# A change to a kernel

A Trainium2 kernel in raw Bass. Each change is traced through the code before it is run; then its result is given, and at the end why.

## The inputs

From the reference program:

~~~python
kernel_name = 'mk_decoder_postln_d1_seqx_r8_c9b5de'
~~~

The reference program's inputs, by name, type and shape:

~~~text
x: float32 [2, 512, 128]
ctx_1024: float32 [2, 32, 128]
L0_attn_Wq: float32 [128, 128]
L0_attn_bq: float32 [128]
L0_attn_Wk: float32 [128, 128]
L0_attn_bk: float32 [128]
L0_attn_Wv: float32 [128, 128]
L0_attn_bv: float32 [128]
L0_attn_Wo: float32 [128, 128]
L0_attn_bo: float32 [128]
L0_attn_rel_key: float32 [256, 8]
L0_xattn_ln_g: float32 [128]
L0_xattn_ln_b: float32 [128]
L0_xattn_Wq: float32 [128, 1024]
L0_xattn_Wkv: float32 [128, 2048]
L0_xattn_Wm: float32 [128, 1024]
L0_xattn_Wo: float32 [1024, 128]
L0_xattn_bo: float32 [128]
L0_ffn_wg: float32 [128, 8]
L0_ffn_W: float32 [8, 128, 128]
L0_ffn_b: float32 [8, 128]
~~~

## The kernel

This version passes the check below. Parts that the changes do not touch are left out, as marked.

~~~python
from contextlib import ExitStack
import concourse.bass as bass
from concourse import mybir
from concourse.alu_op_type import AluOpType as ALU
F32 = mybir.dt.float32
BF16 = mybir.dt.bfloat16
ACT = mybir.ActivationFunctionType
AX = mybir.AxisListType
P = 128
NB, S, E = 2, 512, 128
T = S // P
EPS = 1e-5
NEG = -1e30
H, HD, REL = 16, 8, 256
QI = P // H
GI = 32
GT = GI // QI
G = S // GI
WIN = S - QI
TW = WIN + GI
SCALE_A = HD ** -0.5
def chunks(g):
    return -(-GI * (g + 1) // P)
TR0 = [sum(chunks(k) for k in range(g)) for g in range(G + 1)]
NTR = TR0[G]
assert NTR % 4 == 0
XD, M = 64, 32
NP = 8
KEYS = S + M
KH = KEYS // 2
NU = NP * T
SCALE_B = XD ** -0.5
NE, CAP = 8, NB * S // 8
EXPERT_BANKS = (0, 2, 6)
TT = NB * T
PREP_1 = (1, 3, 5, 7)
WO_0, LN_0, APPLY_0, LN_1, APPLY_1, XN_0 = 17, 18, 20, 21, 23, 24
PIECES_0 = (25, 26, 27, 28)
LNS = ((0, "attention"), (0, "inner"), (1, "attention"), (1, "inner"), (0, "memories"), (1, "memories"))
LN_BEGIN, LN = 2 * T + 1, 3 * T + 1
N_LOADS_A, N_LOADS_B = 8, 9
def decoder_layer(nc, x, ctx, wq, bq, wk, bk, wv, bv, wo, bo, rel, ln_g, ln_b, xwq, xwkv, xwm, xwo, xbo,
                  wg, we, be, out):
    with ExitStack() as stack:
        def sb(name, shape, dt=F32):
            return stack.enter_context(nc.sbuf_tensor(name, shape, dt))
        def sem(name):
            return stack.enter_context(nc.semaphore(name))
# ... lines 49 to 51 left out
        before = sb("before", [P, P], BF16)
# ... lines 53 to 90 left out
        x2 = sb("x2", [P, TT, E])
        w_pair = [sb(f"w_pair{k}", [P, 4, P]) for k in range(2)]
        xnT = [sb(f"xnT{b}", [P, S]) for b in range(NB)]
        q_pair = [sb(f"q_pair{k}", [P, S]) for k in range(2)]
        k_head = [[sb(f"k_head{k}{h}", [P, KEYS]) for h in range(2)] for k in range(2)]
        v_pair = [sb(f"v_pair{k}", [P, T, P]) for k in range(2)]
        vm_pair = [sb(f"vm_pair{k}", [M, P]) for k in range(2)]
        prob_b = [sb(f"prob_b{h}", [P, KEYS]) for h in range(2)]
        stat_b = sb("stat_b", [P, 3, 2])
        probT_b = [sb(f"probT_b{h}", [P, T, P]) for h in range(2)]
        probTm = sb("probTm", [M, 2, P])
        outT_b = sb("outT_b", [P, NP, S])
        x2T = sb("x2T", [P, TT * P])
        lg = sb("lg", [P, TT, NE])
# ... lines 105 to 112 left out
        q_scratch = nc.dram_tensor("q_scratch", (NB, P, S), F32, kind="Internal").ap()
        bank = stack.enter_context(nc.psum_tensor("bank", [P, 8, 512], F32))
# ... lines 115 to 117 left out
        g_const, v_set, pe_set, a_set = sem("g_const"), sem("v_set"), sem("pe_set"), sem("a_set")
# ... lines 119 to 125 left out
        pe_pj, a_pj, v_pj = sem("pe_proj"), sem("a_proj"), sem("v_proj")
        pe_sb, v_maxb, a_expb, v_rcb, v_nb, g_nb = sem("pe_scores_b"), sem("v_max_b"), sem("a_exp_b"), sem("v_recip_b"), sem("v_norm_b"), sem("g_norm_b")
        pe_trb, v_evb, v_evm, a_evb, pe_pvb, a_ob = sem("pe_transposed_b"), sem("v_evac_b"), sem("v_evac_mem"), sem("a_evac_b"), sem("pe_pv_b"), sem("a_out_b")
# ... lines 129 to 135 left out
        def stand_alone(eng, name):
            eng.sem_inc(passed[name])
        block = stack.enter_context(nc.Block())
        @block.sync
        def _(sp):
# ... lines 141 to 156 left out
            def load_pair(p, k):
                for j, src in enumerate((xwq[:, bass.ds(p * P, P)], xwkv[:, bass.ds(p * P, P)],
                                         xwkv[:, bass.ds(p * P + NP * P, P)], xwm[:, bass.ds(p * P, P)])):
                    sp.dma_start(w_pair[k][:, j, :], src).then_inc(ld_pair[k], 16)
            load_pair(0, 0)
            load_pair(1, 1)
            for b in range(NB):
                with sp.Fori(1 - b, NP // 2) as r:
                    for k in range(2):
                        sp.wait_ge(pe_pj, r * 8 + (b * 4 * NP + 4 * (k - 1)))
                        load_pair(r * 2 + k, k)
            for n in range(TT // 4):
# ... lines 169 to 172 left out
        def _(pool):
            def masked(out, base, mult, pattern, op, fill, n):
                pool.wait_ge(g_const, n)
                pool.affine_select(out=out, in_=out, compare_op=op, fill=fill, base=base, pattern=pattern,
                                   channel_multiplier=mult).then_inc(g_const, 1)
            pool.memset(ident[:], 0.0).then_inc(g_const, 1)
            masked(ident[:], 0, 1, [[-1, P]], ALU.not_equal, 1.0, 1)
            pool.memset(head_mask[:], 1.0).then_inc(g_const, 1)
            masked(head_mask[:], 0, 1, [[-HD, H]], ALU.is_ge, 0.0, 3)
            masked(head_mask[:], HD - 1, -1, [[HD, H]], ALU.is_ge, 0.0, 4)
            pool.memset(toep[:], 0.0).then_inc(g_const, 1)
            masked(toep[:], WIN - QI * HD, 1, [[-1, TW]], ALU.is_ge, NEG, 6)
            for k in range(2):
                pool.memset(q_pos[k][:], 0.0).then_inc(g_const, 1)
            pool.memset(ones_row[:], 1.0).then_inc(g_const, 1)
            for k in range(2):
                masked(q_pos[k][:].rearrange("p (t i) h -> p t i h", i=QI), -QI * HD, 1,
                       [[0, GT], [-1, QI], [0, H]], ALU.not_equal, 1.0, 9)
            pool.memset(power[:], -0.5).then_inc(g_const, 1)
            pool.memset(ones_bf[:], 1.0).then_inc(g_const, 1)
            pool.memset(before[:], 1.0).then_inc(g_const, 1)
            masked(before[:], -1, -1, [[1, P]], ALU.is_ge, 0.0, 15)
            pool.iota(rank[:], [[-1, NE]], base=NE, channel_multiplier=0, allow_small_or_imprecise_dtypes=True).then_inc(g_const, 1)
            def build(gg):
                k, b, g = gg % 2, gg // G, gg % G
                if g == 0:
                    pool.wait_ge(a_prep, b + 1)
                if gg >= 2:
                    pool.wait_ge(pe_sa, GT * (gg - 1))
                cols = qT[b][:, GI * g:GI * (g + 1)].unsqueeze(2).broadcast_to([P, GI, H])
                pool.tensor_tensor(q_heads[k][:], cols, head_mask[:].unsqueeze(1).broadcast_to([P, GI, H]),
                                   ALU.mult).then_inc(g_build, 1)
                if g == 0:
                    pool.wait_ge(sc_r, 16 * QI * (b + 1))
                if b > 0:
                    pool.wait_ge(g_build, 2 * gg + 1)
                n = QI * HD
                part = slice(n * b, n * (b + 1))
                rep = q_rep[part, :, GI * g:GI * (g + 1)].rearrange("p h (t i) -> p t i h", i=QI)
                pick = head_mask[part, QI * b:QI * (b + 1)].unsqueeze(1).unsqueeze(3).broadcast_to([n, GT, QI, H])
                pool.tensor_tensor(q_pos[k][0:n].rearrange("p (t i) h -> p t i h", i=QI), rep, pick,
                                   ALU.mult).then_inc(g_build, 1)
                if b > 0:
                    pool.wait_ge(g_build, 2 * gg + 2)
            def rsqrt(n):
                pool.wait_ge(v_ln, LN * n + LN_BEGIN)
                pool.tensor_tensor(rstd[:, 0:T], var_eps[:, 0:T], power[:, 0:T], ALU.pow).then_inc(g_pow, 1)
            def normalise(u):
                pool.wait_ge(v_rcb, u * 2 + 2)
                stand_alone(pool, "pool")
                pool.tensor_scalar(prob_b[1][:], prob_b[1][:], stat_b[:, 2, 1:2], 1.0, ALU.mult,
                                   ALU.mult).then_inc(g_nb, 1)
            for gg in range(NB * G):
                if gg == LN_0 + 3:
                    rsqrt(0)
                if gg == LN_1 + 3:
                    rsqrt(1)
                build(gg)
            for u in range(3):
                normalise(u)
                if u:
                    rsqrt(u + 1)
            with pool.Fori(3, NU + 2) as u:
                normalise(u)
            rsqrt(4)
            with pool.Fori(NU + 2, NB * NU) as u:
                normalise(u)
            rsqrt(5)
            pool.wait_ge(v_lnf, 2 * TT + 1)
            pool.tensor_tensor(rstd[:], var_eps[:], power[:], ALU.pow).then_inc(g_powf, 1)
        @block.scalar
        def _(act):
            def copy(out, in_, done):
                act.activation(out, in_, ACT.Copy).then_inc(done, 1)
            act.dma_start(wo_sb[:], wo).then_inc(ld_b, 16)
            act.dma_start(xwo_sb[:], xwo.rearrange("(c p) n -> p c n", p=P)).then_inc(ld_b, 16)
# ... lines 249 to 257 left out
            copy(rel_ext[:, REL:2 * REL], r_cols, a_set)
            act.activation(rel_ext[:, 0:REL], r_cols[:, 0:1].broadcast_to([HD, REL]), ACT.Copy).then_inc(a_set, 1)
            rest = TW + QI - 2 * REL
            act.activation(rel_ext[:, 2 * REL:], r_cols[:, REL - 1:REL].broadcast_to([HD, rest]), ACT.Copy).then_inc(a_set, 1)
            act.wait_ge(a_set, 3)
            act.wait_ge(g_const, 10)
# ... lines 264 to 270 left out
            def prep_q(b, n):
                act.wait_ge(pe_prep, 4 * b + 2)
                act.activation(qT[b][:], bank[:, n, :], ACT.Identity, bias=bcols[:, 4:5],
                               scale=SCALE_A).then_inc(a_prep, 1)
            def xn_evac(b):
                act.wait_ge(pe_xn, b + 1)
                act.activation(xnT[b][:], bank[:, 7, :], ACT.Identity, bias=bcols[:, 3:4],
                               scale=bcols[:, 2:3]).then_inc(a_xn, 1)
            def exp_a(gg, t):
                act.wait_ge(v_maxa, GT * gg + t + 1)
                n = GI * (gg % G + 1)
                act.activation(prob_a[gg % 2][:, t, 0:n], bank[:, t, 0:n], ACT.Exp,
                               bias=stat_a[:, 0, gg % 2, t:t + 1], scale=1.0,
                               accum_out=stat_a[:, 1, gg % 2, t:t + 1]).then_inc(a_expa, 1)
            def piece(pg, k, j):
                if j == 3:
                    return
                act.wait_ge(pe_pj, pg * 4 + (j + 1))
                if j == 0:
                    act.activation(q_pair[k][:], bank[:, 7, :], ACT.Copy, scale=SCALE_B).then_inc(a_pj, 1)
                if j == 1:
                    copy(k_head[k][0][0:XD, 0:S], bank[0:XD, 7, :], a_pj)
                if j == 2:
                    for h in range(2):
                        part = slice(XD * h, XD * (h + 1))
                        copy(k_head[k][h][part, S:KEYS], bank[part, 7, 0:M], a_pj)
                    copy(vm_pair[k][:], bank[0:M, 7, P:2 * P], a_pj)
            def exp_b(u, h):
                act.wait_ge(v_maxb, u * 2 + (h + 1))
                act.activation(prob_b[h][:].rearrange("p (c n) -> p c n", c=2), bank[:, 2 * h:2 * h + 2, 0:KH],
                               ACT.Exp, bias=stat_b[:, 0, h:h + 1], scale=1.0,
                               accum_out=stat_b[:, 1, h:h + 1]).then_inc(a_expb, 1)
            act.wait_ge(v_set, 1)
            prep_q(0, 4)
            for t in range(GT):
                exp_a(0, t)
            for gg in range(NB * G):
# ... lines 308 to 312 left out
                if gg in PIECES_0:
                    piece(0, 0, PIECES_0.index(gg))
                if gg + 1 < NB * G:
                    exp_a(gg + 1, 0)
                for t in range(GT):
                    if gg + 1 < NB * G and t < GT - 1:
                        exp_a(gg + 1, t + 1)
                    if gg == NB * G - 1 and t < 2:
                        exp_b(0, t)
                    n = gg // G * NTR + TR0[gg % G] + t
                    if t < chunks(gg % G) and n % 2 == 1:
                        rows_n = min(P, GI * (gg % G + 1) - P * t)
                        act.wait_ge(pe_tra, n + 1)
                        copy(probT_a[0:rows_n, t, :], bank[0:rows_n, 5, :], a_eva)
            def unit(pg, k, it, slot=None):
                u = pg * 4 + it
                last = slot == NB * NU - 1
                if not last:
                    exp_b(u + 1, 0)
                act.wait_ge(pe_trb, u * 2 + 2)
                copy(probT_b[1][:], bank[:, 5, :].rearrange("p (c n) -> p c n", n=P), a_evb)
                if not last:
                    exp_b(u + 1, 1)
                if slot == 3:
                    xn_evac(1)
                act.wait_ge(pe_pvb, u + 1)
                p = slot // T % NP if slot is not None else pg - pg_row[0]
                copy(outT_b[:, bass.ds(p, 1), it * P:(it + 1) * P], bank[:, 6, 0:P].unsqueeze(1), a_ob)
                if slot is None or slot < NB * NU - T:
                    piece(pg + 1, 1 - k, it)
            pg_row = [0]
            for b in range(NB):
# ... lines 345 to 360 left out
        def _(pe):
            def transpose_to(out, in_, k=P):
                return pe.transpose(out, in_, ident[0:k, 0:k])
            def add_bias(n, row):
                return pe.matmul(bank[:, n, :], ones_row[:], rows[:, row, :].unsqueeze(1).broadcast_to([1, T, E]),
                                 start=False, stop=True, skip_group_check=True)
# ... lines 367 to 371 left out
            def setup_rest():
                pe.wait_ge(ld_b, 16 * N_LOADS_B)
                for c in range(2):
                    for e in range(4):
                        last = transpose_to(bank[:, 1 + c, e * E:(e + 1) * E], we_sb[:, 4 * c + e, :])
                    last.then_inc(pe_set, 1)
                transpose_to(bank[:, 3, 0:NB * M], ctx_sb[:], NB * M).then_inc(pe_set, 1)
            setup_rest()
            pe.wait_ge(v_set, 6)
            pe.wait_ge(a_set, 6)
            def prep_x(b):
                pe.wait_ge(ld_x[b], 16)
                for t in range(T):
                    last = transpose_to(bank[:, 7, t * P:(t + 1) * P], x_sb[b][:, t, :])
                last.then_inc(pe_prep, 1)
            def prep(b, j, n):
                if j < 2:
                    pe.matmul(bank[:, n, :], wqkv[:, j, :], xT[:], start=True, stop=True).then_inc(pe_prep, 1)
                else:
                    for t in range(T):
                        pe.matmul(bank[:, n, t * E:(t + 1) * E], xT[:, t * P:(t + 1) * P], wqkv[:, 2, :],
                                  start=(t == 0), stop=False, skip_group_check=True)
                    add_bias(n, 0).then_inc(pe_prep, 1)
            def scores_a(gg, t):
# ... lines 396 to 408 left out
                pe.matmul(bank[:, t, 0:n], q_pos[gg % 2][:, tile, :], toep[:, first:first + n],
                          start=False, stop=True).then_inc(pe_sa, 1)
            def evacuated(n):
                pe.wait_ge((v_eva, a_eva)[n % 2], n // 2 + 1)
# ... lines 413 to 442 left out
            def wo_a(b):
                pe.wait_ge(v_oa, 2 * G * (b + 1))
                for t in range(T):
                    pe.matmul(bank[:, 7, t * E:(t + 1) * E], outT_a[b][:, t * P:(t + 1) * P], wo_sb[:],
                              start=(t == 0), stop=False, skip_group_check=True)
                add_bias(7, 1).then_inc(pe_wo, 1)
            def xn_transposes(b):
                pe.wait_ge(v_ln, LN * (2 * b + 2))
                for t in range(T):
                    last = transpose_to(bank[:, 7, t * P:(t + 1) * P], x1n[:, t, :])
                last.then_inc(pe_xn, 1)
            def piece(pg, k, row, j):
                first = isinstance(pg, int) and pg == 0
                if j == 0:
                    if not first:
                        pe.wait_ge(v_pj, pg * 2)
                    pe.wait_ge(ld_pair[k], pg * 32 + (2 - k) * 32)
                    pe.matmul(bank[:, 7, :], w_pair[k][:, 0, :], xnT[row][:], start=True, stop=True).then_inc(pe_pj, 1)
                if j == 1:
                    pe.wait_ge(a_pj, pg * 5 + 1)
                    pe.matmul(bank[:, 7, :], w_pair[k][:, 1, :], xnT[row][:], start=True, stop=True).then_inc(pe_pj, 1)
                if j == 2:
                    memories = ctxT[:, row * M:(row + 1) * M]
                    pe.wait_ge(a_pj, pg * 5 + 2)
                    pe.wait_ge(v_pj, pg * 2 + 1)
                    pe.matmul(bank[:, 7, 0:M], w_pair[k][:, 3, :], memories, start=True, stop=True)
                    pe.matmul(bank[0:M, 7, P:2 * P], memories, w_pair[k][:, 3, :], start=True,
                              stop=True).then_inc(pe_pj, 1)
                if j == 3:
                    pe.wait_ge(a_pj, pg * 5 + 5)
                    for t in range(T):
                        last = pe.matmul(bank[:, 7, t * P:(t + 1) * P], xnT[row][:, t * P:(t + 1) * P],
                                         w_pair[k][:, 2, :], start=True, stop=True)
                    last.then_inc(pe_pj, 1)
            def scores_b(pg, k, it, h):
                if it == 0 and h == 0:
                    pe.wait_ge(a_pj, pg * 5 + 5)
                    pe.wait_ge(v_pj, pg * 2 + 1)
                for c in range(2):
                    last = pe.matmul(bank[:, 2 * h + c, 0:KH], q_pair[k][:, it * P:(it + 1) * P],
                                     k_head[k][h][:, c * KH:(c + 1) * KH], start=True, stop=True)
                last.then_inc(pe_sb, 1)
            pe.wait_ge(v_set, 6)
            pe.wait_ge(a_set, 6)
            prep_x(0)
            pe.wait_ge(v_prep, 1)
# ... lines 489 to 528 left out
            def wo_b(pairs, tiles):
                for p in pairs:
                    for t in tiles:
                        pe.matmul(bank[:, 7, t * E:(t + 1) * E], outT_b[:, p, t * P:(t + 1) * P],
                                  xwo_sb[:, p, :], start=(p == 0 and t == 0), stop=False, skip_group_check=True)
            def unit(pg, k, row, it, slot=None):
                u = pg * 4 + it
                for h in range(2):
                    if slot == 0 and h == 0:
                        evacuated(NB * NTR - 2)
                        evacuated(NB * NTR - 1)
                        pe.wait_ge(v_oa, 2 * NB * G)
                    pe.wait_ge((v_nb, g_nb)[h], u + 1)
                    if h == 0 and slot != 0:
                        pe.wait_ge(a_ob, u)
                    stand_alone(pe, "pe")
                    for c in range(T):
                        transpose_to(bank[:, 4 + h, c * P:(c + 1) * P], prob_b[h][:, c * P:(c + 1) * P])
                    transpose_to(bank[0:M, 6, h * P:(h + 1) * P], prob_b[h][:, S:KEYS]).then_inc(pe_trb, 1)
                    if it < T - 1:
                        scores_b(pg, k, it + 1, h)
                    elif slot != NB * NU - 1:
                        scores_b(pg + 1, 1 - k, 0, h)
                    if slot == 0 and h == 0:
                        pe.wait_ge(v_pj, 2)
                        wo_a(1)
                    if slot == NU and h == 0:
                        pe.wait_ge(v_pj, NP * 2 + 2)
                        wo_b(range(NP), range(T))
                        add_bias(7, 2).then_inc(pe_wob, 1)
                if slot == 0:
                    pe.wait_ge(v_za, 2)
                if slot == 3:
                    pe.wait_ge(a_pj, 10)
                    xn_transposes(1)
                    pe.wait_ge(a_xn, 2)
                if slot == NU:
                    pe.wait_ge(v_zb, 1)
                if slot is None or slot < NB * NU - T:
                    piece(pg + 1, 1 - k, (slot + T) // NU if slot is not None else row, it)
                elif it > 0:
                    wo_b(range(NP - 1), (it - 1, ))
                pe.wait_ge(v_evb, u + 1)
                pe.wait_ge(v_evm, u + 1)
                pe.wait_ge(a_evb, u + 1)
                if it == 0:
                    pe.wait_ge(v_pj, pg * 2 + 2)
                for c in range(T + 1):
                    for h in range(2):
                        half = slice(XD * h, XD * (h + 1))
                        if c < T:
                            vals, probs = v_pair[k][:, c, half], probT_b[h][:, c, :]
                        else:
                            vals, probs = vm_pair[k][:, half], probTm[:, h, :]
                        last = pe.matmul(bank[half, 6, 0:P], vals, probs, start=(c == 0), stop=(c == T),
                                         tile_position=(0, XD * h))
                last.then_inc(pe_pvb, 1)
            for b in range(NB):
                for it in range(T):
                    unit(b * NP, 0, b, it, b * NU + it)
                with pe.Fori(0, NP // 2 - 1) as r:
                    for k in (1, 0):
                        for it in range(T):
# ... lines 592 to 594 left out
            wo_b(range(NP - 1), (T - 1, ))
            pe.wait_ge(a_ob, NB * NU)
            wo_b((NP - 1, ), range(T))
            add_bias(7, 2).then_inc(pe_wob, 1)
# ... lines 599 to 614 left out
            pe.matmul(bank[:, 3, 0:TT * NE], before[:], chosen_bf[:].rearrange("p t e -> p (t e)"),
                      start=False, stop=True, skip_group_check=True).then_inc(pe_m, 1)
            pe.wait_ge(v_m, 11)
            pe.wait_ge(v_zb, NB)
# ... lines 619 to 623 left out
            for t in range(TT):
# ... lines 625 to 631 left out
                pe.matmul(bank[:, 4 + t % 2, 0:E], coefT[:, t * P:(t + 1) * P], be_sb[:], start=True,
                          stop=True).then_inc(pe_y, 1)
        @block.vector
        def _(dve):
            dve.wait_ge(ld_a, 16 * N_LOADS_A)
            dve.tensor_scalar(bcols[:, 4:5], bcols[:, 0:1], SCALE_A, None, ALU.mult).then_inc(v_set, 1)
            dve.wait_ge(g_const, 5)
            dve.tensor_reduce(quad_mask[:], head_mask[:].rearrange("p (c q) -> p q c", q=4), AX.X,
                              ALU.add).then_inc(v_set, 1)
            for k in range(2):
                dve.memset(k_head[k][0][XD:, :], 0.0).then_inc(v_set, 1)
                dve.memset(k_head[k][1][0:XD, :], 0.0).then_inc(v_set, 1)
            dve.wait_ge(v_set, 6)
            def prep_x(b):
                dve.wait_ge(pe_prep, b * 4 + 1)
                dve.tensor_copy(xT[:], bank[:, 7, :]).then_inc(v_prep, 1)
            def prep_k(b, n):
                dve.wait_ge(pe_prep, b * 4 + 3)
                dve.tensor_scalar(kT[b][:], bank[:, n, :], bcols[:, 1:2], None, ALU.add).then_inc(v_prep, 1)
            def prep_v(b, n):
                dve.wait_ge(pe_prep, b * 4 + 4)
                dve.tensor_copy(v_sb[b][:], bank[:, n, :].rearrange("p (t e) -> p t e", e=E)).then_inc(v_prep, 1)
            def max_a(gg, t):
                dve.wait_ge(pe_sa, GT * gg + t + 1)
                dve.tensor_reduce(stat_a[:, 0, gg % 2, t:t + 1], bank[:, t, 0:GI * (gg % G + 1)], AX.X, ALU.max,
                                  negate=True).then_inc(v_maxa, 1)
            def normalise_a(gg, t):
                dve.wait_ge(a_expa, GT * gg + t + 1)
                dve.reciprocal(stat_a[:, 2, gg % 2, t:t + 1], stat_a[:, 1, gg % 2, t:t + 1]).then_inc(v_rca, 1)
                dve.wait_ge(v_rca, GT * gg + t + 1)
                row = prob_a[gg % 2][:, t, 0:GI * (gg % G + 1)]
                dve.tensor_scalar(row, row, stat_a[:, 2, gg % 2, t:t + 1], None, ALU.mult).then_inc(v_na, 1)
            def ln_begin(i, src):
                v0 = LN * i
                for t in range(T):
                    dve.bn_stats(stats[:, t, :], src[:, t, :]).then_inc(v_ln, 1)
                for t in range(T):
                    dve.wait_ge(v_ln, v0 + t + 1)
                    dve.bn_aggr(moments[:, t, :], stats[:, t, :]).then_inc(v_ln, 1)
                dve.wait_ge(v_ln, v0 + 2 * T)
                dve.tensor_scalar(var_eps[:, 0:T], moments[:, 0:T, 1], EPS, None, ALU.add).then_inc(v_ln, 1)
            def ln_apply(i, src, out):
                dve.wait_ge(g_pow, i + 1)
                for t in range(T):
                    dve.tensor_scalar(out[:, t, :], src[:, t, :], moments[:, t, 0:1], rstd[:, t:t + 1],
                                      ALU.subtract, ALU.mult).then_inc(v_ln, 1)
                dve.wait_ge(v_ln, LN * (i + 1))
            def row_tiles(tile, b):
                return tile[:, b * T:(b + 1) * T, :]
            def residual_a(b):
                dve.wait_ge(pe_wo, b + 1)
                dve.tensor_tensor(row_tiles(z, b), bank[:, 7, :].rearrange("p (t e) -> p t e", e=E), x_sb[b][:],
                                  ALU.add).then_inc(v_za, 1)
                dve.wait_ge(v_za, b + 1)
            def residual_b(b):
                dve.wait_ge(pe_wob, b + 1)
                dve.tensor_tensor(row_tiles(z, b), bank[:, 7, :].rearrange("p (t e) -> p t e", e=E), x1[b][:],
                                  ALU.add).then_inc(v_zb, 1)
                dve.wait_ge(v_zb, b + 1)
            def piece(pg, k, j):
                if j == 1:
                    dve.wait_ge(pe_pj, pg * 4 + 2)
                    dve.tensor_copy(k_head[k][1][XD:P, 0:S], bank[XD:P, 7, :]).then_inc(v_pj, 1)
                if j == 3:
                    dve.wait_ge(pe_pj, pg * 4 + 4)
                    dve.tensor_copy(v_pair[k][:], bank[:, 7, :].rearrange("p (t n) -> p t n", n=P)).then_inc(v_pj, 1)
            def max_b(u, h):
                dve.wait_ge(pe_sb, u * 2 + (h + 1))
                dve.tensor_reduce(stat_b[:, 0, h:h + 1], bank[:, 2 * h:2 * h + 2, 0:KH], AX.XY, ALU.max,
                                  negate=True).then_inc(v_maxb, 1)
            def recip_b(u, h):
                dve.wait_ge(a_expb, u * 2 + (h + 1))
                dve.reciprocal(stat_b[:, 2, h:h + 1], stat_b[:, 1, h:h + 1]).then_inc(v_rcb, 1)
                if h == 0:
                    dve.wait_ge(v_rcb, u * 2 + 1)
                    stand_alone(dve, "dve")
                    dve.tensor_scalar(prob_b[0][:], prob_b[0][:], stat_b[:, 2, 0:1], None, ALU.mult).then_inc(v_nb, 1)
            prep_x(0)
            prep_k(0, 5)
            prep_v(0, 6)
# ... lines 712 to 715 left out
            for gg in range(NB * G):
# ... lines 717 to 730 left out
                    ln_begin(1, x1[0])
                if gg == APPLY_1:
                    ln_apply(1, x1[0], x1n)
                if gg in PIECES_0:
                    piece(0, 0, PIECES_0.index(gg))
                if gg + 1 < NB * G:
                    max_a(gg + 1, 0)
                else:
                    max_b(0, 0)
                for t in range(GT):
                    if gg + 1 < NB * G and t < GT - 1:
                        max_a(gg + 1, t + 1)
                    n = b * NTR + TR0[g] + t
# ... lines 744 to 749 left out
                    elif t == 0:
                        max_b(0, 1)
                    elif t < 3:
                        recip_b(0, t - 1)
                dve.wait_ge(pe_pva, gg + 1)
                dve.tensor_tensor(o_masked[:], bank[:, 6, 0:P].rearrange("p (i q) -> p i q", q=4),
                                  quad_mask[:].unsqueeze(1).broadcast_to([P, GI, 4]), ALU.mult).then_inc(v_oa, 1)
                dve.wait_ge(v_oa, 2 * gg + 1)
                dve.tensor_reduce(outT_a[b][:, GI * g:GI * (g + 1)], o_masked[:], AX.X, ALU.add).then_inc(v_oa, 1)
            def unit(pg, k, it, slot=None):
                u = pg * 4 + it
                last = slot == NB * NU - 1
                dve.wait_ge(pe_trb, u * 2 + 1)
                dve.tensor_copy(probT_b[0][:], bank[:, 4, :].rearrange("p (c n) -> p c n", n=P)).then_inc(v_evb, 1)
                if not last:
                    max_b(u + 1, 0)
                if slot == 0:
                    residual_a(1)
                if slot == NU:
                    residual_b(0)
                dve.wait_ge(pe_trb, u * 2 + 2)
                dve.tensor_copy(probTm[:], bank[0:M, 6, 0:2 * P].rearrange("p (h n) -> p h n", n=P)).then_inc(v_evm, 1)
                if not last:
                    recip_b(u + 1, 0)
                    max_b(u + 1, 1)
                if slot is None or slot < NB * NU - T:
                    piece(pg + 1, 1 - k, it)
                if not last:
                    recip_b(u + 1, 1)
                if slot == 0:
                    ln_begin(2, row_tiles(z, 1))
                if slot == 1:
                    ln_apply(2, row_tiles(z, 1), x1[1])
                    ln_begin(3, x1[1])
                if slot == 2:
                    ln_apply(3, x1[1], x1n)
                if slot == NU:
                    ln_begin(4, row_tiles(z, 0))
                if slot == NU + 2:
                    ln_apply(4, row_tiles(z, 0), row_tiles(x2, 0))
# ... lines 790 to 801 left out
            def step(ins, n):
                ins.then_inc(v_m, 1)
                dve.wait_ge(v_m, n)
            def over_experts(col):
                return tok[:, col, :].unsqueeze(2).broadcast_to([P, TT, NE])
# ... lines 807 to 823 left out
            dve.wait_ge(v_gate, 2)
            dve.tensor_tensor(tok[:, 3, :], tok[:, 1, :], tok[:, 2, :], ALU.mult).then_inc(v_gate, 1)
            dve.wait_ge(v_gate, 3)
            dve.wait_ge(pe_m, 3)
# ... lines 828 to 849 left out
            dve.wait_ge(v_lnf, 2 * TT)
            dve.tensor_scalar(var_eps[:], moments[:, :, 1], EPS, None, ALU.add).then_inc(v_lnf, 1)
            dve.wait_ge(g_powf, 1)
            for t in range(TT):
                dve.tensor_scalar(y_out[:, t, :], z[:, t, :], moments[:, t, 0:1], rstd[:, t:t + 1],
                                  ALU.subtract, ALU.mult).then_inc(v_lnf, 1)
_INS = ['x', 'ctx_1024', 'L0_attn_Wq', 'L0_attn_bq', 'L0_attn_Wk', 'L0_attn_bk', 'L0_attn_Wv', 'L0_attn_bv',
        'L0_attn_Wo', 'L0_attn_bo', 'L0_attn_rel_key', 'L0_xattn_ln_g', 'L0_xattn_ln_b', 'L0_xattn_Wq',
        'L0_xattn_Wkv', 'L0_xattn_Wm', 'L0_xattn_Wo', 'L0_xattn_bo', 'L0_ffn_wg', 'L0_ffn_W', 'L0_ffn_b']
def kernel(**inputs):
# ... lines 860 to 864 left out
    for name in _INS:
        a = np.ascontiguousarray(inputs[name])
        arrays[f"in_{name}"] = a
        args.append(nc.dram_tensor(f"in_{name}", a.shape, mybir.dt.from_np(a.dtype), kind="ExternalInput").ap())
    out = nc.dram_tensor("out_x", (NB, S, E), F32, kind="ExternalOutput").ap()
# ... lines 870 to 872 left out
~~~

## The check

Each version is built for the chip and then run in the instruction-level simulator with its race detector on. The run must end, and the outputs must be finite and agree with the reference within bounds. A version can fail by a data race, a semaphore race, a deadlock, NaN or inf, wrong values, a read of memory that it has not written, or a refusal by the build. The simulator fills memory that was never written with NaN and refuses most reads of bytes that still belong to an earlier tile.

## Change 1, to the kernel above

~~~diff
--- before.py
+++ after.py
@@ -3,6 +3,7 @@
 from concourse import mybir
 from concourse.alu_op_type import AluOpType as ALU
 F32 = mybir.dt.float32
+F32R = mybir.dt.float32r
 BF16 = mybir.dt.bfloat16
 ACT = mybir.ActivationFunctionType
 AX = mybir.AxisListType
@@ -39,6 +40,11 @@
 LNS = ((0, "attention"), (0, "inner"), (1, "attention"), (1, "inner"), (0, "memories"), (1, "memories"))
 LN_BEGIN, LN = 2 * T + 1, 3 * T + 1
 N_LOADS_A, N_LOADS_B = 8, 9
+OWN = (slice(0, XD), slice(XD, 2 * XD))
+OTHER = OWN[::-1]
+TOKENS = (slice(0, S), slice(M, KEYS))
+MEMORIES = (slice(S, KEYS), slice(0, M))
+A_PJ, V_PJ = 11, 6
 def decoder_layer(nc, x, ctx, wq, bq, wk, bk, wv, bv, wo, bo, rel, ln_g, ln_b, xwq, xwkv, xwm, xwo, xbo,
                   wg, we, be, out):
     with ExitStack() as stack:
@@ -91,14 +97,15 @@
         x2 = sb("x2", [P, TT, E])
         w_pair = [sb(f"w_pair{k}", [P, 4, P]) for k in range(2)]
         xnT = [sb(f"xnT{b}", [P, S]) for b in range(NB)]
-        q_pair = [sb(f"q_pair{k}", [P, S]) for k in range(2)]
-        k_head = [[sb(f"k_head{k}{h}", [P, KEYS]) for h in range(2)] for k in range(2)]
+        q_high = [sb(f"q_high{k}", [P, 2, S], F32R) for k in range(2)]
+        q_low = [sb(f"q_low{k}", [P, 2, S], F32R) for k in range(2)]
+        k_split = [sb(f"k_split{k}", [P, 2, KEYS], F32R) for k in range(2)]
         v_pair = [sb(f"v_pair{k}", [P, T, P]) for k in range(2)]
-        vm_pair = [sb(f"vm_pair{k}", [M, P]) for k in range(2)]
-        prob_b = [sb(f"prob_b{h}", [P, KEYS]) for h in range(2)]
+        vm_pair = [sb(f"vm_pair{k}", [2 * M, P]) for k in range(2)]
+        prob_b = [sb(f"prob_b{i}", [P, 2, KEYS]) for i in range(2)]
         stat_b = sb("stat_b", [P, 3, 2])
         probT_b = [sb(f"probT_b{h}", [P, T, P]) for h in range(2)]
-        probTm = sb("probTm", [M, 2, P])
+        probTm = sb("probTm", [2 * M, P])
         outT_b = sb("outT_b", [P, NP, S])
         x2T = sb("x2T", [P, TT * P])
         lg = sb("lg", [P, TT, NE])
@@ -217,10 +224,11 @@
             def rsqrt(n):
                 pool.wait_ge(v_ln, LN * n + LN_BEGIN)
                 pool.tensor_tensor(rstd[:, 0:T], var_eps[:, 0:T], power[:, 0:T], ALU.pow).then_inc(g_pow, 1)
-            def normalise(u):
+            def normalise(u, i):
                 pool.wait_ge(v_rcb, u * 2 + 2)
                 stand_alone(pool, "pool")
-                pool.tensor_scalar(prob_b[1][:], prob_b[1][:], stat_b[:, 2, 1:2], 1.0, ALU.mult,
+                row = prob_b[i][:, 1, :]
+                pool.tensor_scalar(row, row, stat_b[:, 2, 1:2], 1.0, ALU.mult,
                                    ALU.mult).then_inc(g_nb, 1)
             for gg in range(NB * G):
                 if gg == LN_0 + 3:
@@ -228,15 +236,17 @@
                 if gg == LN_1 + 3:
                     rsqrt(1)
                 build(gg)
-            for u in range(3):
-                normalise(u)
-                if u:
+            for u in range(4):
+                normalise(u, u % 2)
+                if u in (1, 2):
                     rsqrt(u + 1)
-            with pool.Fori(3, NU + 2) as u:
-                normalise(u)
+            with pool.Fori(2, NU // 2 + 1) as r:
+                for i in range(2):
+                    normalise(r * 2 + i, i)
             rsqrt(4)
-            with pool.Fori(NU + 2, NB * NU) as u:
-                normalise(u)
+            with pool.Fori(NU // 2 + 1, NU) as r:
+                for i in range(2):
+                    normalise(r * 2 + i, i)
             rsqrt(5)
             pool.wait_ge(v_lnf, 2 * TT + 1)
             pool.tensor_tensor(rstd[:], var_eps[:], power[:], ALU.pow).then_inc(g_powf, 1)
@@ -283,24 +293,28 @@
                                bias=stat_a[:, 0, gg % 2, t:t + 1], scale=1.0,
                                accum_out=stat_a[:, 1, gg % 2, t:t + 1]).then_inc(a_expa, 1)
             def piece(pg, k, j):
-                if j == 3:
-                    return
                 act.wait_ge(pe_pj, pg * 4 + (j + 1))
                 if j == 0:
-                    act.activation(q_pair[k][:], bank[:, 7, :], ACT.Copy, scale=SCALE_B).then_inc(a_pj, 1)
+                    for to in (OWN, OTHER):
+                        for h in range(2):
+                            act.activation(q_high[k][to[h], h, :], bank[OWN[h], 7, :], ACT.Copy,
+                                           scale=SCALE_B).then_inc(a_pj, 1)
                 if j == 1:
-                    copy(k_head[k][0][0:XD, 0:S], bank[0:XD, 7, :], a_pj)
+                    for h in range(2):
+                        copy(k_split[k][OWN[h], h, TOKENS[h]], bank[OWN[h], 7, :], a_pj)
                 if j == 2:
                     for h in range(2):
-                        part = slice(XD * h, XD * (h + 1))
-                        copy(k_head[k][h][part, S:KEYS], bank[part, 7, 0:M], a_pj)
-                    copy(vm_pair[k][:], bank[0:M, 7, P:2 * P], a_pj)
-            def exp_b(u, h):
+                        copy(k_split[k][OWN[h], h, MEMORIES[h]], bank[OWN[h], 7, 0:M], a_pj)
+                    for h in range(2):
+                        copy(vm_pair[k][M * h:M * (h + 1), OWN[h]], bank[0:M, 7, P + XD * h:P + XD * (h + 1)], a_pj)
+                if j == 3:
+                    copy(v_pair[k][:], bank[:, 7, :].rearrange("p (t n) -> p t n", n=P), a_pj)
+            def exp_b(u, h, i):
                 act.wait_ge(v_maxb, u * 2 + (h + 1))
-                act.activation(prob_b[h][:].rearrange("p (c n) -> p c n", c=2), bank[:, 2 * h:2 * h + 2, 0:KH],
+                act.activation(prob_b[i][:, h, :].rearrange("p (c n) -> p c n", c=2), bank[:, 2 * h:2 * h + 2, 0:KH],
                                ACT.Exp, bias=stat_b[:, 0, h:h + 1], scale=1.0,
                                accum_out=stat_b[:, 1, h:h + 1]).then_inc(a_expb, 1)
-            act.wait_ge(v_set, 1)
+            act.wait_ge(v_set, 8)
             prep_q(0, 4)
             for t in range(GT):
                 exp_a(0, t)
@@ -318,7 +332,7 @@
                     if gg + 1 < NB * G and t < GT - 1:
                         exp_a(gg + 1, t + 1)
                     if gg == NB * G - 1 and t < 2:
-                        exp_b(0, t)
+                        exp_b(0, t, 0)
                     n = gg // G * NTR + TR0[gg % G] + t
                     if t < chunks(gg % G) and n % 2 == 1:
                         rows_n = min(P, GI * (gg % G + 1) - P * t)
@@ -328,11 +342,11 @@
                 u = pg * 4 + it
                 last = slot == NB * NU - 1
                 if not last:
-                    exp_b(u + 1, 0)
+                    exp_b(u + 1, 0, 1 - it % 2)
                 act.wait_ge(pe_trb, u * 2 + 2)
                 copy(probT_b[1][:], bank[:, 5, :].rearrange("p (c n) -> p c n", n=P), a_evb)
                 if not last:
-                    exp_b(u + 1, 1)
+                    exp_b(u + 1, 1, 1 - it % 2)
                 if slot == 3:
                     xn_evac(1)
                 act.wait_ge(pe_pvb, u + 1)
@@ -377,7 +391,7 @@
                     last.then_inc(pe_set, 1)
                 transpose_to(bank[:, 3, 0:NB * M], ctx_sb[:], NB * M).then_inc(pe_set, 1)
             setup_rest()
-            pe.wait_ge(v_set, 6)
+            pe.wait_ge(v_set, 8)
             pe.wait_ge(a_set, 6)
             def prep_x(b):
                 pe.wait_ge(ld_x[b], 16)
@@ -455,34 +469,37 @@
                 first = isinstance(pg, int) and pg == 0
                 if j == 0:
                     if not first:
-                        pe.wait_ge(v_pj, pg * 2)
+                        pe.wait_ge(a_pj, pg * A_PJ)
                     pe.wait_ge(ld_pair[k], pg * 32 + (2 - k) * 32)
                     pe.matmul(bank[:, 7, :], w_pair[k][:, 0, :], xnT[row][:], start=True, stop=True).then_inc(pe_pj, 1)
                 if j == 1:
-                    pe.wait_ge(a_pj, pg * 5 + 1)
+                    pe.wait_ge(a_pj, pg * A_PJ + 4)
+                    pe.wait_ge(v_pj, pg * V_PJ + 2)
                     pe.matmul(bank[:, 7, :], w_pair[k][:, 1, :], xnT[row][:], start=True, stop=True).then_inc(pe_pj, 1)
                 if j == 2:
                     memories = ctxT[:, row * M:(row + 1) * M]
-                    pe.wait_ge(a_pj, pg * 5 + 2)
-                    pe.wait_ge(v_pj, pg * 2 + 1)
+                    pe.wait_ge(a_pj, pg * A_PJ + 6)
+                    pe.wait_ge(v_pj, pg * V_PJ + 4)
                     pe.matmul(bank[:, 7, 0:M], w_pair[k][:, 3, :], memories, start=True, stop=True)
                     pe.matmul(bank[0:M, 7, P:2 * P], memories, w_pair[k][:, 3, :], start=True,
                               stop=True).then_inc(pe_pj, 1)
                 if j == 3:
-                    pe.wait_ge(a_pj, pg * 5 + 5)
+                    pe.wait_ge(a_pj, pg * A_PJ + 10)
+                    pe.wait_ge(v_pj, pg * V_PJ + 6)
                     for t in range(T):
                         last = pe.matmul(bank[:, 7, t * P:(t + 1) * P], xnT[row][:, t * P:(t + 1) * P],
                                          w_pair[k][:, 2, :], start=True, stop=True)
                     last.then_inc(pe_pj, 1)
             def scores_b(pg, k, it, h):
                 if it == 0 and h == 0:
-                    pe.wait_ge(a_pj, pg * 5 + 5)
-                    pe.wait_ge(v_pj, pg * 2 + 1)
+                    pe.wait_ge(a_pj, pg * A_PJ + 10)
+                    pe.wait_ge(v_pj, pg * V_PJ + 6)
                 for c in range(2):
-                    last = pe.matmul(bank[:, 2 * h + c, 0:KH], q_pair[k][:, it * P:(it + 1) * P],
-                                     k_head[k][h][:, c * KH:(c + 1) * KH], start=True, stop=True)
+                    for q in (q_high, q_low):
+                        last = pe.matmul(bank[:, 2 * h + c, 0:KH], q[k][:, h, it * P:(it + 1) * P],
+                                         k_split[k][:, h, c * KH:(c + 1) * KH], start=(q is q_high), stop=(q is q_low))
                 last.then_inc(pe_sb, 1)
-            pe.wait_ge(v_set, 6)
+            pe.wait_ge(v_set, 8)
             pe.wait_ge(a_set, 6)
             prep_x(0)
             pe.wait_ge(v_prep, 1)
@@ -539,27 +556,30 @@
                         evacuated(NB * NTR - 1)
                         pe.wait_ge(v_oa, 2 * NB * G)
                     pe.wait_ge((v_nb, g_nb)[h], u + 1)
-                    if h == 0 and slot != 0:
+                    if h == 1 and slot != 0:
                         pe.wait_ge(a_ob, u)
                     stand_alone(pe, "pe")
                     for c in range(T):
-                        transpose_to(bank[:, 4 + h, c * P:(c + 1) * P], prob_b[h][:, c * P:(c + 1) * P])
-                    transpose_to(bank[0:M, 6, h * P:(h + 1) * P], prob_b[h][:, S:KEYS]).then_inc(pe_trb, 1)
+                        last = transpose_to(bank[:, 4 + h, c * P:(c + 1) * P], prob_b[it % 2][:, h, TOKENS[h].start + c * P:TOKENS[h].start + (c + 1) * P])
+                    if h == 1:
+                        last = transpose_to(bank[0:2 * M, 6, P:2 * P], prob_b[it % 2][:].rearrange("p h n -> p (h n)")[:, S:S + 2 * M])
+                    last.then_inc(pe_trb, 1)
                     if it < T - 1:
                         scores_b(pg, k, it + 1, h)
                     elif slot != NB * NU - 1:
                         scores_b(pg + 1, 1 - k, 0, h)
                     if slot == 0 and h == 0:
-                        pe.wait_ge(v_pj, 2)
+                        pe.wait_ge(a_pj, A_PJ)
                         wo_a(1)
                     if slot == NU and h == 0:
-                        pe.wait_ge(v_pj, NP * 2 + 2)
+                        pe.wait_ge(a_pj, (NP + 1) * A_PJ)
                         wo_b(range(NP), range(T))
                         add_bias(7, 2).then_inc(pe_wob, 1)
                 if slot == 0:
                     pe.wait_ge(v_za, 2)
                 if slot == 3:
-                    pe.wait_ge(a_pj, 10)
+                    pe.wait_ge(a_pj, A_PJ + 10)
+                    pe.wait_ge(v_pj, V_PJ + 6)
                     xn_transposes(1)
                     pe.wait_ge(a_xn, 2)
                 if slot == NU:
@@ -572,16 +592,12 @@
                 pe.wait_ge(v_evm, u + 1)
                 pe.wait_ge(a_evb, u + 1)
                 if it == 0:
-                    pe.wait_ge(v_pj, pg * 2 + 2)
-                for c in range(T + 1):
+                    pe.wait_ge(a_pj, pg * A_PJ + A_PJ)
+                pe.matmul(bank[:, 6, 0:P], vm_pair[k][:], probTm[:], start=True, stop=False, skip_group_check=True)
+                for c in range(T):
                     for h in range(2):
-                        half = slice(XD * h, XD * (h + 1))
-                        if c < T:
-                            vals, probs = v_pair[k][:, c, half], probT_b[h][:, c, :]
-                        else:
-                            vals, probs = vm_pair[k][:, half], probTm[:, h, :]
-                        last = pe.matmul(bank[half, 6, 0:P], vals, probs, start=(c == 0), stop=(c == T),
-                                         tile_position=(0, XD * h))
+                        last = pe.matmul(bank[OWN[h], 6, 0:P], v_pair[k][:, c, OWN[h]], probT_b[h][:, c, :],
+                                         start=False, stop=(c == T - 1), tile_position=(0, XD * h), skip_group_check=True)
                 last.then_inc(pe_pvb, 1)
             for b in range(NB):
                 for it in range(T):
@@ -639,9 +655,9 @@
             dve.tensor_reduce(quad_mask[:], head_mask[:].rearrange("p (c q) -> p q c", q=4), AX.X,
                               ALU.add).then_inc(v_set, 1)
             for k in range(2):
-                dve.memset(k_head[k][0][XD:, :], 0.0).then_inc(v_set, 1)
-                dve.memset(k_head[k][1][0:XD, :], 0.0).then_inc(v_set, 1)
-            dve.wait_ge(v_set, 6)
+                for h in range(2):
+                    dve.memset(q_low[k][OTHER[h], h, :].bitcast(F32), 0.0).then_inc(v_set, 1)
+                dve.memset(vm_pair[k][:], 0.0).then_inc(v_set, 1)
             def prep_x(b):
                 dve.wait_ge(pe_prep, b * 4 + 1)
                 dve.tensor_copy(xT[:], bank[:, 7, :]).then_inc(v_prep, 1)
@@ -689,23 +705,27 @@
                                   ALU.add).then_inc(v_zb, 1)
                 dve.wait_ge(v_zb, b + 1)
             def piece(pg, k, j):
-                if j == 1:
-                    dve.wait_ge(pe_pj, pg * 4 + 2)
-                    dve.tensor_copy(k_head[k][1][XD:P, 0:S], bank[XD:P, 7, :]).then_inc(v_pj, 1)
-                if j == 3:
-                    dve.wait_ge(pe_pj, pg * 4 + 4)
-                    dve.tensor_copy(v_pair[k][:], bank[:, 7, :].rearrange("p (t n) -> p t n", n=P)).then_inc(v_pj, 1)
+                dve.wait_ge(a_pj, pg * A_PJ + (4, 6, 10)[j])
+                for h in range(2):
+                    if j == 0:
+                        dve.scalar_tensor_tensor(out=q_low[k][OWN[h], h, :], in0=bank[OWN[h], 7, :], scalar=SCALE_B,
+                                                 in1=q_high[k][OWN[h], h, :].bitcast(F32), op0=ALU.mult,
+                                                 op1=ALU.subtract).then_inc(v_pj, 1)
+                    else:
+                        keys, cols = (TOKENS, MEMORIES)[j - 1][h], (S, M)[j - 1]
+                        dve.tensor_tensor(k_split[k][OTHER[h], h, keys], bank[OWN[h], 7, 0:cols],
+                                          k_split[k][OWN[h], h, keys].bitcast(F32), ALU.subtract).then_inc(v_pj, 1)
             def max_b(u, h):
                 dve.wait_ge(pe_sb, u * 2 + (h + 1))
                 dve.tensor_reduce(stat_b[:, 0, h:h + 1], bank[:, 2 * h:2 * h + 2, 0:KH], AX.XY, ALU.max,
                                   negate=True).then_inc(v_maxb, 1)
-            def recip_b(u, h):
+            def recip_b(u, h, i):
                 dve.wait_ge(a_expb, u * 2 + (h + 1))
                 dve.reciprocal(stat_b[:, 2, h:h + 1], stat_b[:, 1, h:h + 1]).then_inc(v_rcb, 1)
                 if h == 0:
                     dve.wait_ge(v_rcb, u * 2 + 1)
                     stand_alone(dve, "dve")
-                    dve.tensor_scalar(prob_b[0][:], prob_b[0][:], stat_b[:, 2, 0:1], None, ALU.mult).then_inc(v_nb, 1)
+                    dve.tensor_scalar(prob_b[i][:, 0, :], prob_b[i][:, 0, :], stat_b[:, 2, 0:1], None, ALU.mult).then_inc(v_nb, 1)
             prep_x(0)
             prep_k(0, 5)
             prep_v(0, 6)
@@ -731,8 +751,8 @@
                     ln_begin(1, x1[0])
                 if gg == APPLY_1:
                     ln_apply(1, x1[0], x1n)
-                if gg in PIECES_0:
-                    piece(0, 0, PIECES_0.index(gg))
+                if gg in PIECES_0[1:]:
+                    piece(0, 0, PIECES_0.index(gg) - 1)
                 if gg + 1 < NB * G:
                     max_a(gg + 1, 0)
                 else:
@@ -750,7 +770,7 @@
                     elif t == 0:
                         max_b(0, 1)
                     elif t < 3:
-                        recip_b(0, t - 1)
+                        recip_b(0, t - 1, 0)
                 dve.wait_ge(pe_pva, gg + 1)
                 dve.tensor_tensor(o_masked[:], bank[:, 6, 0:P].rearrange("p (i q) -> p i q", q=4),
                                   quad_mask[:].unsqueeze(1).broadcast_to([P, GI, 4]), ALU.mult).then_inc(v_oa, 1)
@@ -759,23 +779,25 @@
             def unit(pg, k, it, slot=None):
                 u = pg * 4 + it
                 last = slot == NB * NU - 1
+                projects = slot is None or slot < NB * NU - T
+                if projects and it == 3:
+                    piece(pg + 1, 1 - k, 2)
                 dve.wait_ge(pe_trb, u * 2 + 1)
                 dve.tensor_copy(probT_b[0][:], bank[:, 4, :].rearrange("p (c n) -> p c n", n=P)).then_inc(v_evb, 1)
                 if not last:
                     max_b(u + 1, 0)
+                if projects and it in (1, 2):
+                    piece(pg + 1, 1 - k, it - 1)
                 if slot == 0:
                     residual_a(1)
                 if slot == NU:
                     residual_b(0)
                 dve.wait_ge(pe_trb, u * 2 + 2)
-                dve.tensor_copy(probTm[:], bank[0:M, 6, 0:2 * P].rearrange("p (h n) -> p h n", n=P)).then_inc(v_evm, 1)
+                dve.tensor_copy(probTm[:], bank[0:2 * M, 6, P:2 * P]).then_inc(v_evm, 1)
                 if not last:
-                    recip_b(u + 1, 0)
+                    recip_b(u + 1, 0, 1 - it % 2)
                     max_b(u + 1, 1)
-                if slot is None or slot < NB * NU - T:
-                    piece(pg + 1, 1 - k, it)
-                if not last:
-                    recip_b(u + 1, 1)
+                    recip_b(u + 1, 1, 1 - it % 2)
                 if slot == 0:
                     ln_begin(2, row_tiles(z, 1))
                 if slot == 1:
~~~

### Trace

1. The hunks, in order.
- Constants: `F32R`, `OWN`, `OTHER`, `TOKENS`, `MEMORIES`, `A_PJ=11`, `V_PJ=6`.
- Buffers: `q_pair` and `k_head` become `q_high`, `q_low`, `k_split` (float32r). `vm_pair` is [64,128], `prob_b` is indexed by unit parity and holds both heads, `probTm` is [64,128].
- Pool: `normalise(u, i)` and new loop bounds.
- ScalarE: `piece` makes 4+2+4+1 increments of `a_pj`; `exp_b` takes `i`; the wait on `v_set` becomes 8.
- TensorE: waits on `a_pj`/`v_pj` rescaled; two-pass `scores_b`; `a_ob` wait moved to `h == 1`; one combined memory transpose; one memory matmul ahead of the token matmuls on bank 6.
- VectorE: new memsets, a dropped self-wait, new `piece` (2+2+2 increments) at new places, `recip_b` with `i`.

2. Counts. `v_set`: scaled bias 1, `quad_mask` 1, then per k two `q_low` memsets and one `vm_pair` memset, so 2+6=8, matching every `v_set, 8`. `a_pj`: j=0 loops `to` × h = 4, j=1 gives 6, j=2 gives 10, j=3 gives 11. `v_pj`: 2, 4, 6. All thresholds (+4, +6, +10, +11; +2, +4, +6) agree. At the last group, 16 groups give 176 and 96.

3. Is the dropped `dve.wait_ge(v_set, 6)` needed for `quad_mask`? Its reader follows `dve.wait_ge(pe_pva, gg + 1)`, and TensorE has passed `pe.wait_ge(v_set, 8)` before any of that work. ScalarE's blocks of `vm_pair` follow `act.wait_ge(v_set, 8)`. The later `q_low` writes go to `OWN` rows, disjoint from the memset rows.

4. First writers and arithmetic of the scores. `q_high[k][:, h, :]` gets the high part in both halves. `k_split` gets high keys in `OWN` rows and `bank - high` in `OTHER` rows; tokens and memories cover all 544 columns for either head. `q_low` holds the low part in `OWN` and zero in `OTHER`. The two matmuls give qh·kh + qh·kl + ql·kh; only ql·kl is lost, which is small. Start on `q_high` and stop on `q_low` are in the same bank `2*h+c`, 272 columns, within one bank.

5. Operand legality. The VectorE ops take one PSUM input and one SBUF input, both at `OWN[h]`; the Trainium skill's PSUM page allows one PSUM tensor input. Outputs go to start partitions 0 or 64. ScalarE's `vm_pair` copy reads partitions 0:32 and writes 0:32 or 32:64. Both operands of each score matmul are float32r. The memset goes through `.bitcast(F32)`; zero is exact in either type. Whether the builder objects to that view is not shown, and the Trainium skill does not say.

6. Memories. Flattening `p h n` puts columns 512:544 on head 0's memories and 544:576 on head 1's first 32 columns, which are its memories by `MEMORIES[1]`. The transpose lands in `bank[0:64, 6, 128:256]`. With `vm_pair` block diagonal, `vm_pair.T @ probTm` gives each head its own half. Its `start=True` writes all four quadrants of bank 6, columns 0:128, so the token matmuls with `start=False` accumulate. The bits cleared elsewhere in bank 6 matter to nobody, and `probTm` was read out before, by `pe.wait_ge(v_evm, u + 1)`. Row tiles: the memory matmul takes 64 rows from row 0 and the token ones all 128, so they share rows 0:63.

7. Does the `h == 0` part of a unit now touch bank 6 early? It writes bank 4 and scores banks 0 and 1, and at slots 0 and 32 also bank 7, but not bank 6. Bank 6 is written first in `h == 1`, after `pe.wait_ge(a_ob, u)`. At slot 0 the `v_oa` wait covers it.

8. `prob_b` parity: u = 4·pg + it, so u%2 = it%2. `exp_b(u+1, 0)` writes the other buffer, last read by unit u-1's combined transpose. It waits on `v_maxb`, which follows `pe_sb` of u+1, issued after those transposes; matmuls complete in order by the TensorE page. Head 0's memory columns read in `h == 1` were normalised by VectorE, waited on by `v_nb` at `h == 0`.
Pool: 0..3, then r=2..16 gives 4..33, `rsqrt(4)`, then r=17..31 gives 34..63. Every unit occurs once, and `rsqrt(2)`, `rsqrt(3)` still follow units 1 and 2.

9. Is there a cycle in the moved pieces? In a middle group, TensorE j=0 is in unit 0 and ScalarE evacuates it at unit 0's end. VectorE's j=0 part is in unit 1 after `max_b(u+1, 0)`, needing only that. TensorE j=1 in unit 1 needs `v_pj` +2, now met. ScalarE j=1 ends unit 1; VectorE j=1 sits mid unit 2; TensorE j=2 follows in unit 2. ScalarE j=2 ends unit 2. VectorE's j=2 part runs at the start of unit 3, before its `pe_trb` wait, and TensorE's next-group `scores_b` at unit 3, h=0 needs exactly it. Nothing there waits on unit 3's own transposes, so no cycle closes.
For group 0, VectorE uses groups 26, 27, 28 for j=0, 1, 2, after ScalarE's 25, 26, 27. TensorE's placement there is left out, so its order against `pv_a` is not checked.

10. Bank 7 between engines: VectorE waits for ScalarE's last read in each of j=0..2, and j=3 is ScalarE alone. TensorE's next write waits on both. Slot 0's `wo_a(1)` waits `a_pj` 11. Slot 3's `xn_transposes(1)` waits 21 and 12, i.e. group 1 through j=2. `v_pair` is read in unit 0 after `pg * A_PJ + A_PJ`.

11. What else did the old `a_ob` wait at `h == 0` protect? At slot 32, `wo_b(range(NP), range(T))` runs inside the `h == 0` pass and reads `outT_b[:, 7, 384:512]`, written by ScalarE in unit 31 with `a_ob` reaching 32. The explicit wait now comes later, at `h == 1`. Is the read unordered? Before it stands `pe.wait_ge(a_pj, (NP + 1) * A_PJ)`, that is 99. Increment 99 is group 8's j=3, now a ScalarE copy, and in ScalarE's `unit` it follows the `outT_b` copy in unit 31. The PSUM page calls ScalarE's queue strict FIFO, and engine increments fire at completion, so 99 implies the earlier copy finished. The order holds, through a different instruction than before. In the tail, `wo_b` at it>0 comes after the `h == 1` wait, and the last pair after `a_ob, NB * NU`.

12. Space: q buffers add 12,288 bytes per partition, `prob_b` 4,352, `probTm` gives back 512. Other buffers are left out, so no total can be formed.

13. Weighing. No fault certain on every schedule was found. The riskiest access is the slot-32 read of `outT_b`, ordered only by the `a_pj` wait of 99 through ScalarE's FIFO; a detector that does not credit that would report a data race. Lesser risks are the builder's view of the float32r memset and the unseen group-0 placement. The forecast is a pass.

Verdict before the run: it passes the check (chance of passing: 73 in 100).

### Result

The version passed the check.

## Why change 1 passed

A near version failed with a data race:

~~~text
RaceCondition: Single-core race (core 0)
WRITE(prob_b) without proper synchronization with prior op READ(prob_b) which is PE instruction #972, but this WRITE is only synchronized with PE instructions through #962.
Prior Instruction I-2847 :  PE Matmult out=[dt.float32@bank_set+3200:[[4096, 64], [1, 128]]] in=[dt.float32@ident_set:[[128, 128], [1, 128]], dt.float32@prob_b_set+512:[[1088, 128], [1, 64]]] start_tensor_calc=True stop_tensor_calc=True is_transpose=True tile_size=(128, 64) tile_position=(0, 0)  update:S[pe_transposed_b]++1
[cut]
~~~

From that version to this one (the hunks that bear on the fault; 6 others are left out):

~~~diff
--- before.py
+++ after.py
@@ -103,5 +103,5 @@
         v_pair = [sb(f"v_pair{k}", [P, T, P]) for k in range(2)]
         vm_pair = [sb(f"vm_pair{k}", [2 * M, P]) for k in range(2)]
-        prob_b = sb("prob_b", [P, 2, KEYS])
+        prob_b = [sb(f"prob_b{i}", [P, 2, KEYS]) for i in range(2)]
         stat_b = sb("stat_b", [P, 3, 2])
         probT_b = [sb(f"probT_b{h}", [P, T, P]) for h in range(2)]
@@ -307,7 +310,7 @@
                 if j == 3:
                     copy(v_pair[k][:], bank[:, 7, :].rearrange("p (t n) -> p t n", n=P), a_pj)
-            def exp_b(u, h):
+            def exp_b(u, h, i):
                 act.wait_ge(v_maxb, u * 2 + (h + 1))
-                act.activation(prob_b[:, h, :].rearrange("p (c n) -> p c n", c=2), bank[:, 2 * h:2 * h + 2, 0:KH],
+                act.activation(prob_b[i][:, h, :].rearrange("p (c n) -> p c n", c=2), bank[:, 2 * h:2 * h + 2, 0:KH],
                                ACT.Exp, bias=stat_b[:, 0, h:h + 1], scale=1.0,
                                accum_out=stat_b[:, 1, h:h + 1]).then_inc(a_expb, 1)
@@ -330,5 +333,5 @@
                         exp_a(gg + 1, t + 1)
                     if gg == NB * G - 1 and t < 2:
-                        exp_b(0, t)
+                        exp_b(0, t, 0)
                     n = gg // G * NTR + TR0[gg % G] + t
                     if t < chunks(gg % G) and n % 2 == 1:
@@ -340,9 +343,9 @@
                 last = slot == NB * NU - 1
                 if not last:
-                    exp_b(u + 1, 0)
+                    exp_b(u + 1, 0, 1 - it % 2)
                 act.wait_ge(pe_trb, u * 2 + 2)
                 copy(probT_b[1][:], bank[:, 5, :].rearrange("p (c n) -> p c n", n=P), a_evb)
                 if not last:
-                    exp_b(u + 1, 1)
+                    exp_b(u + 1, 1, 1 - it % 2)
                 if slot == 3:
                     xn_evac(1)
@@ -558,7 +561,7 @@
                     stand_alone(pe, "pe")
                     for c in range(T):
-                        last = transpose_to(bank[:, 4 + h, c * P:(c + 1) * P], prob_b[:, h, TOKENS[h].start + c * P:TOKENS[h].start + (c + 1) * P])
+                        last = transpose_to(bank[:, 4 + h, c * P:(c + 1) * P], prob_b[it % 2][:, h, TOKENS[h].start + c * P:TOKENS[h].start + (c + 1) * P])
                     if h == 1:
-                        last = transpose_to(bank[0:2 * M, 6, P:2 * P], prob_b[:].rearrange("p h n -> p (h n)")[:, S:S + 2 * M])
+                        last = transpose_to(bank[0:2 * M, 6, P:2 * P], prob_b[it % 2][:].rearrange("p h n -> p (h n)")[:, S:S + 2 * M])
                     last.then_inc(pe_trb, 1)
                     if it < T - 1:
~~~

The easiest place to break was the combined memory transpose. It reads `prob_b[it % 2]` flattened, `[:, S:S + 2 * M]`, which is 32 columns of head 0 and 32 of head 1, and it is issued only in the `h == 1` pass of unit u. `exp_b(u + 1, 0, 1 - it % 2)` is freed earlier: it waits on `v_maxb`, which follows `pe_sb` of unit u+1, head 0, issued in unit u's `h == 0` pass. That chain reaches TensorE only up to a point before the combined transpose.

With one `prob_b`, the write of unit u+1's head 0 therefore meets a read that nothing orders. The near version's message shows this: the prior read is the Matmult with 64 columns at `prob_b_set+512`, updating `pe_transposed_b`, PE instruction #972, while the write is synchronized only through #962. The writer is not named; it is likely `exp_b(u + 1, 0)`.

Here `prob_b` is a list of two, and `1 - it % 2` sends unit u+1 to the other tensor. Its last combined transpose was unit u-1's, which precedes unit u's `h == 0` scores on TensorE. The rule comes from the message (a write must be synchronized with the prior read); the Trainium skill's TensorE page supports matmuls completing in program order.

On a chip. No chip run of this version is shown, and a pass in the simulator leaves that open.

The trace in hindsight. The forecast was right. Step 8 decided it: the other buffer was last read by unit u-1's combined transpose, before the scores that release `exp_b(u+1, 0)`. Its Pool count holds: 0..3, 4..33, 34..63. Step 13 ranked the slot-32 read of `outT_b` as riskiest; the run accepted the `a_pj` value 99 = 9·11.

Step 12's count, "q buffers add 12,288 bytes per partition", can be redone from the shapes. Old `q_pair` and `k_head` took 4,096 + 8,704 = 12,800; the new three take 8,192 + 8,192 + 8,704 = 25,088, so 12,288 is the net of queries and keys together, while the q buffers alone add 16,384 - 4,096 = 12,288. That number therefore stands.

The result settles the float32r memset view and group 0's placement, the second of which rested on left-out lines, for the checker only.

To carry over. When a read of one head's buffer is moved into a later pass so that heads can share one instruction, check whether the next unit's writer was released by work issued before that read; if so, it needs a second buffer, a later wait, or the releasing work issued behind the read.
